# A change to a kernel

A Trainium2 kernel in raw Bass. Each change is traced through the code before it is run; then its result is given, and at the end why.

## The inputs

The reference program's inputs, by name, type and shape:

~~~text
x: float32 [3125, 256]
src: int32 [50000]
dst: int32 [50000]
L0_gnn_weight: float32 [256, 256]
L0_gnn_attn_l: float32 [4, 64]
L0_gnn_attn_r: float32 [4, 64]
L0_ffn_attention_mask: float32 [8, 1, 1, 128]
L0_ffn_wr: float32 [256, 1]
L0_ffn_br: float32 [1]
L0_ffn_w1: float32 [256, 1024]
L0_ffn_b1: float32 [1024]
L0_ffn_w2: float32 [1024, 256]
L0_ffn_b2: float32 [256]
L1_gnn_W: float32 [256, 256]
L1_gnn_b: float32 [256]
L1_ffn_W_fx: float32 [256, 512]
L1_ffn_b_fx: float32 [512]
L1_ffn_W_x: float32 [256, 512]
L1_ffn_b_x: float32 [512]
L1_ffn_W_slice: float32 [64, 64]
L1_ffn_b_slice: float32 [64]
L1_ffn_W_q: float32 [64, 64]
L1_ffn_W_k: float32 [64, 64]
L1_ffn_W_v: float32 [64, 64]
L1_ffn_W_out: float32 [512, 256]
L1_ffn_b_out: float32 [256]
L1_ffn_temperature: float32 [1, 8, 1, 1]
L2_gnn_W: float32 [256, 256]
L2_gnn_b: float32 [256]
L2_ffn_router_w: float32 [8, 256]
L2_ffn_w1: float32 [8, 256, 256]
L2_ffn_b1: float32 [8, 256]
L2_ffn_w2: float32 [8, 256, 256]
L2_ffn_b2: float32 [8, 256]
L3_gnn_W: float32 [256, 8, 32]
L3_gnn_att_src: float32 [8, 32]
L3_gnn_att_dst: float32 [8, 32]
L3_gnn_bias: float32 [256]
L3_ffn_Wr: float32 [256, 8]
L3_ffn_br: float32 [8]
L3_ffn_W1: float32 [8, 256, 512]
L3_ffn_b1: float32 [8, 512]
L3_ffn_W2: float32 [8, 512, 256]
L3_ffn_b2: float32 [8, 256]
L3_ffn_gamma: float32 [256]
L3_ffn_beta: float32 [256]
~~~

## The kernel

This version passes the check below. Parts that the changes do not touch are left out, as marked.

~~~python
import concourse.bass as bass
from concourse import mybir
from contextlib import ExitStack
F32 = mybir.dt.float32
I32 = mybir.dt.int32
BF16 = mybir.dt.bfloat16
ALU = mybir.AluOpType
ACT = mybir.ActivationFunctionType
AX = mybir.AxisListType
ds = bass.ds
P = 128
D = 256
KB = D // P
N_NODES = 3125
N_EDGES = 50000
NT = (N_NODES + P - 1) // P
REST = N_NODES - (NT - 1) * P
CH = 5
NC = NT // CH
CW = CH * P
HALF = CW // 2
ROW = 264
ET = 392
SLOTS = 416
GRP = 8
NG = 4
# ... lines 27 to 29 left out
KSEL = 1561
# ... lines 31 to 34 left out
AHEAD = 5
def tiles_before(st):
    return NT * ORDER.index(st)
def rows_before(st):
    return NT * GNNS.index(st)
class Chain:
    def __init__(self, sem):
        self.sem, self.done, self.turn = sem, 0, 0
    def mark(self, ins):
        ins.then_inc(self.sem, 1)
        self.done += 1
    def sync(self, eng):
        eng.wait_ge(self.sem, self.turn + self.done)
    def step(self, eng, ins):
        self.mark(ins)
        self.sync(eng)
    def enter(self, i, per):
        self.turn, self.first = i * per, self.done
    def leave(self, n, per):
        assert self.done - self.first == per, (self.done - self.first, per)
        self.done, self.turn = self.first + n * per, 0
def build(nc, a, out):
    ctx = ExitStack()
    with ctx:
# ... lines 59 to 61 left out
        def sem(name):
            if name not in sems:
                sems[name] = ctx.enter_context(nc.semaphore(name))
            return sems[name]
        X = sb("X", [P, NT * D])
        ACC = sb("ACC", [P, NT * ROW])
        BIG = sb("BIG", [P, 12800])
        XS = sb("XS", [P, CH * D])
# ... lines 70 to 74 left out
        OH = sb("OH", [P, 2 * GRP * P])
        SRCI = sb("SRCI", [P, SLOTS + GRP * NG], I32)
        DREL = sb("DREL", [P, SLOTS + GRP * NG])
        IDX = sb("IDX", [P, NG * GRP], I32)
        WROW = sb("WROW", [1, 512], I32)
        IDENT = sb("IDENT", [P, P])
        ONES = sb("ONES", [P, P])
# ... lines 82 to 85 left out
        LOWER = sb("LOWER", [P, P])
# ... lines 87 to 93 left out
        T1 = sb("T1", [P, NT])
        T2 = sb("T2", [P, NT])
        DINV = sb("DINV", [P, NT])
        SMALL = sb("SMALL", [P, 6 * 200])
        IDN = sb("IDN", [P, 2 * NT], I32)
        SLI = sb("SLI", [P, 4], I32)
        SLF = sb("SLF", [P, 16])
        TMP = sb("TMP", [P, 2 * ROW])
        COEF = sb("COEF", [P, NT])
        CSTB = sb("CSTB", [P, 13 * D])
        B1 = sb("B1", [P, 16])
        PB = [ctx.enter_context(nc.psum_tensor(f"PB{i}", [P, 512], F32)) for i in range(8)]
        table = nc.dram_tensor("table", (NT * P, ROW), F32, kind="Internal").ap()
        wtab = nc.dram_tensor("wtab", (1, NT * P), F32, kind="Internal").ap()
        G = BIG[:, 0:BODY * ROW]
        RANKROW = BIG[:, 5120:5120 + NT * P]
        JUNK = BIG[:, 5120 + NT * P:5120 + 2 * NT * P]
        HT = BIG[:, 0:8 * CW]
# ... lines 112 to 117 left out
        ob = OH[:, 0:HB * P].bitcast(BF16)
        oa = TMP[:, 0:HB * NT].bitcast(BF16)
# ... lines 120 to 124 left out
        def tile(buf, t, w=D, stride=D):
            return buf[:, ds(t * stride, w)]
# ... lines 127 to 134 left out
        LBIAS = CSTB[:, 9 * D:11 * D]
        SWT = BIG[:, :]
        VW, MO, MM = ACC[0:64, 0:2048], ACC[0:64, 2048:3072], ACC[:, 4096:5120]
        TOKT = XS[:, 0:1024]
        NORM, RN, RNB, KT, VT = SW[0:1, 0:512], SW[0:1, 512:1024], SW[0:64, 512:1024], SW[0:64, 1024:1536], SW[0:64, 1536:2048]
        TOK, QT, ATT, ATTT = XT[0:64, 0:512], XT[0:64, 512:1024], SW[0:64, 0:512], SW[0:64, 2048:2560]
        ROUTER = CSTB[:, 12 * D:12 * D + 16]
        B2D = ACC[0:8 * CH, 0:CH * D]
        COMBW = SMALL[:, 960:960 + P]
        COMB = COMBW[:, 0:8 * CH]
        COMBT = SMALL[0:8 * CH, 800:800 + P]
        AD = SMALL[:, 0:16 * NT]
        OH4, OHT = WA, WB
        WHEAD = sb("WHEAD", [1, 512], I32)
# ... lines 149 to 154 stand in the diff
            sp.dma_start(dst2, a["dst"].rearrange("(p c) -> p c", p=P)).then_inc(sem("ld_dst"), 16)
            sp.wait_ge(sem("x_padded"), 1)
            sp.dma_start(X[:, 0:(NT - 1) * D].rearrange("p (t c) -> p t c", c=D),
                         a["x"][0:(NT - 1) * P, :].rearrange("(t p) c -> p t c", p=P)).then_inc(sem("ld_x"), 16)
            sp.dma_start(X[0:REST, (NT - 1) * D:NT * D], a["x"][(NT - 1) * P:N_NODES, :]).then_inc(sem("ld_x"), 16)
            with nc.allow_non_contiguous_dma(reason="edge index columns"):
                sp.dma_start(IDN[:, 0:NT], a["dst"][0:NT * P].rearrange("(t p) -> p t", p=P)).then_inc(sem("ld_idn"), 16)
# ... lines 162 to 164 left out
            sp.dma_start(CSTB[:, 0:D], a["L0_gnn_attn_l"].rearrange("h d -> (h d)").partition_broadcast(P)).then_inc(sem("ld_w0"), 16)
            sp.dma_start(CSTB[:, D:2 * D], a["L0_gnn_attn_r"].rearrange("h d -> (h d)").partition_broadcast(P)).then_inc(sem("ld_w0"), 16)
            def store_table(st):
                for c in range(NC):
                    sp.wait_ge(sem("rows"), rows_before(st) + AHEAD + (c + 1) * CH)
                    sp.dma_start(table[c * CW:(c + 1) * CW, :].rearrange("(t p) c -> p t c", p=P),
                                 ACC[:, c * CH * ROW:(c + 1) * CH * ROW].rearrange("p (t c) -> p t c", c=ROW)).then_inc(sem("table_stored"), 16)
                    sp.wait_ge(sem("table_stored"), (GNNS.index(st) * NC + c + 1) * 16)
# ... lines 173 to 177 left out
            sp.dma_start(CSTB[:, 2 * D:3 * D], a["L0_ffn_b2"].partition_broadcast(P)).then_inc(sem("ld_f0"), 16)
            sp.dma_start(CSTB[:, 3 * D:4 * D], a["L0_ffn_wr"].rearrange("a b -> (a b)").partition_broadcast(P)).then_inc(sem("ld_f0"), 16)
            sp.dma_start(SLF[:, 15:16], a["L0_ffn_br"].partition_broadcast(P)).then_inc(sem("ld_f0"), 16)
            sp.wait_ge(sem("f0_scoreT"), 1)
            sp.dma_start(wtab.rearrange("a (t p) -> (a t) p", p=P), TMP[0:NT, 0:P]).then_inc(sem("f0_wtab"), 16)
            sp.wait_ge(sem("f0_wtab"), 16)
            sp.dma_start(RANKROW, wtab.rearrange("a b -> (a b)").partition_broadcast(P)).then_inc(sem("f0_rankrow"), 16)
            for n, name in ((4, "L1_gnn_b"), (5, "L2_gnn_b"), (6, "L3_gnn_bias"), (7, "L3_ffn_gamma"), (8, "L3_ffn_beta")):
                sp.dma_start(CSTB[:, n * D:(n + 1) * D], a[name].partition_broadcast(P)).then_inc(sem("ld_bias"), 16)
# ... lines 187 to 217 left out
            sp.dma_start(CSTB[:, 0:D], a["L3_gnn_att_src"].rearrange("h d -> (h d)").partition_broadcast(P)).then_inc(sem("ld_w3"), 16)
            sp.dma_start(CSTB[:, D:2 * D], a["L3_gnn_att_dst"].rearrange("h d -> (h d)").partition_broadcast(P)).then_inc(sem("ld_w3"), 16)
# ... lines 220 to 223 left out
            for k in range(2):
# ... lines 225 to 232 left out
                sp.dma_start(CSTB[:, k * D:(k + 1) * D], one("L3_ffn_b2").rearrange("e c -> (e c)").partition_broadcast(P)).then_inc(sem("ld_f3"), 16)
            sp.wait_ge(sem("finished"), 1)
            sp.dma_start(out[0:(NT - 1) * P, :].rearrange("(t p) c -> p t c", p=P),
                         X[:, 0:(NT - 1) * D].rearrange("p (t c) -> p t c", c=D)).then_inc(sem("stored"), 16)
            sp.dma_start(out[(NT - 1) * P:N_NODES, :], X[0:REST, (NT - 1) * D:NT * D]).then_inc(sem("stored"), 16)
            sp.wait_ge(sem("stored"), 32)
        @block.gpsimd
        def _(g):
# ... lines 241 to 256 left out
            g.wait_ge(sem("table_stored"), 16 * NC)
            g.wait_ge(sem("ld_idn"), 32)
            for t in range(NT):
                g.indirect_dma_start(out=BIG[:, t * ROW:(t + 1) * ROW], out_offset=None, in_=table,
                                     in_offset=bass.IndirectOffsetOnAxis(ap=IDN[:, t:t + 1], axis=0)).then_inc(sem("g0_gathered"), 16)
                g.indirect_dma_start(out=ACC[:, t * ROW:(t + 1) * ROW], out_offset=None, in_=table,
                                     in_offset=bass.IndirectOffsetOnAxis(ap=IDN[:, NT + t:NT + t + 1], axis=0)).then_inc(sem("g0_gathered"), 16)
            def gather_slots(tb, st):
                g.wait_ge(sem("table_stored"), (GNNS.index(tb) + 1) * NC * 16)
# ... lines 266 to 268 left out
                with g.Fori(0, TURNS) as i:
                    for q in range(NG):
                        n = i * BODY + q * GRP
                        r = (q + 2) % NG
                        g.wait_ge(sem(f"{st}_mm"), BODY + n - GRP)
                        g.wait_ge(sem(f"{st}_ix"), i * NG + q + 1)
                        g.tensor_copy(IDX[:, r * GRP:(r + 1) * GRP], SRCI[:, ds(n + 2 * GRP, GRP)]).then_inc(sem(f"{st}_ix"), 1)
                        for k in range(q * GRP, (q + 1) * GRP):
                            g.indirect_dma_start(out=G[:, k * ROW:(k + 1) * ROW], out_offset=None, in_=table,
                                                 in_offset=bass.IndirectOffsetOnAxis(ap=IDX[:, k:k + 1], axis=0)).then_inc(sem(f"{st}_in{q}"), 16)
                g.wait_ge(sem(f"{st}_ix"), TURNS * NG + 2)
# ... lines 280 to 282 left out
            for k in range(GRP):
                g.indirect_dma_start(out=G[:, k * ROW:(k + 1) * ROW], out_offset=None, in_=table,
                                     in_offset=bass.IndirectOffsetOnAxis(ap=IDX[:, k:k + 1], axis=0)).then_inc(sem("a3_in0"), 16)
        @block.tensor
        def _(pe):
# ... lines 288 to 293 left out
            with pe.Fori(0, ET // (2 * HB)) as i:
# ... lines 295 to 302 left out
            pe.matmul(PB[6][:, 0:NT], ONES[:, :], T1[:, :], start=True, stop=True).then_inc(sem("totals"), 1)
# ... lines 304 to 309 left out
            def turn(st, c, j):
                n = c * CH + j
                pe.wait_ge(sem("xs"), tiles_before(st) + n + 1)
                pe.wait_ge(sem("xt"), tiles_before(st) + AHEAD + n + 1 - (1 if j == 0 else 2))
                for b in range(KB):
                    mm = pe.transpose(PB[j % 2][:, b * P:(b + 1) * P], XS[:, j * D + b * P:j * D + (b + 1) * P], IDENT[:, :])
                mm.then_inc(sem("tp"), 1)
            def project(st, width):
                pe.sem_inc(sem(f"{st}_mm"), AHEAD)
                with pe.Fori(0, NC) as c:
                    for j in range(CH):
                        turn(st, c, j)
                    for j in range(CH):
                        n = c * CH + j
                        pe.wait_ge(sem("xt"), tiles_before(st) + AHEAD + n + 1)
                        pe.wait_ge(sem("rows"), rows_before(st) + AHEAD + n + 1 - CH)
                        for b in range(KB):
                            mm = pe.matmul(PB[2 + j][:, 0:width], XT[:, b * CW + j * P:b * CW + (j + 1) * P],
                                           WG[:, b * GW:b * GW + width], start=(b == 0), stop=(b == KB - 1))
                        mm.then_inc(sem(f"{st}_mm"), 1)
            pe.wait_ge(sem("g0_weights"), 1)
# ... lines 331 to 339 stand in the diff
                        pe.wait_ge(sem(f"{st}_act"), AHEAD + n + 1 - 2)
                        for s in range(2):
                            for b in range(KB):
# ... lines 343 to 348 stand in the diff
                        pe.wait_ge(sem(f"{st}_out"), AHEAD + n + 1 - (1 if j == 0 else 2))
                        for h in range(8):
# ... lines 351 to 356 stand in the diff
            pe.wait_ge(sem("f0_scoreT"), 1)
            ffn("f0", WA, WB)
            def sum_slots(st, width):
                pe.sem_inc(sem(f"{st}_mm"), BODY)
                with pe.Fori(0, TURNS) as i:
                    for q in range(NG):
                        pe.wait_ge(sem(f"{st}_in{q}"), 16 * GRP * (i + 1))
                        pe.wait_ge(sem(f"{st}_oh"), i * NG + q + 1)
                        for k in range(GRP):
                            n = i * BODY + q * GRP + k
                            pe.wait_ge(sem(f"{st}_acc"), BODY + n + 1 - GRP)
                            pe.matmul(PB[k][:, 0:width], OH[:, ((q % 2) * GRP + k) * P:((q % 2) * GRP + k + 1) * P],
                                      G[:, (q * GRP + k) * ROW:(q * GRP + k) * ROW + width], start=True, stop=True).then_inc(sem(f"{st}_mm"), 1)
# ... lines 370 to 372 left out
            def slices(st):
# ... lines 374 to 385 left out
                for k in (4, 5):
                    pe.matmul(PB[k][:, :], ONES[:, :], TMP[:, 0:512], start=True, stop=False, skip_group_check=True)
                pe.matmul(PB[6][0:1, :], ONES[:, 0:1], TMP[:, 0:512], start=True, stop=False, skip_group_check=True)
                with pe.Fori(0, NC) as c:
                    for j in range(CH):
                        turn(st, c, j)
                    for j in range(CH):
                        n = c * CH + j
                        pe.wait_ge(sem("xt"), tiles_before(st) + AHEAD + n + 1)
# ... lines 395 to 399 left out
                    for j in range(CH):
# ... lines 401 to 403 left out
                        for b in range(KB):
                            pe.matmul(PB[4 + b][:, :], XS[:, j * D + b * P:j * D + (b + 1) * P], w, start=False, stop=False, skip_group_check=True)
# ... lines 406 to 410 left out
                for k in (4, 5):
                    pe.matmul(PB[k][:, :], ONES[:, :], TMP[:, 0:512], start=False, stop=True, skip_group_check=True)
                pe.matmul(PB[6][0:1, :], ONES[:, 0:1], TMP[:, 0:512], start=False, stop=True, skip_group_check=True).then_inc(sem(f"{st}_sums"), 1)
                pe.wait_ge(sem(f"{st}_norm"), 1)
                for h in range(8):
                    o = slice(h * 64, h * 64 + 64)
# ... lines 417 to 425 left out
                for h in range(8):
                    o = slice(h * 64, h * 64 + 64)
# ... lines 428 to 445 left out
                with pe.Fori(0, NC) as c:
# ... lines 447 to 455 left out
                    for j in range(CH):
                        n = c * CH + j
                        pe.wait_ge(sem(f"{st}_out"), AHEAD + n + 1 - (1 if j == 0 else 2))
# ... lines 459 to 465 left out
            def experts(st):
                pe.sem_inc(sem(f"{st}_hid"), AHEAD)
                with pe.Fori(0, NC) as c:
                    pe.wait_ge(sem(f"{st}_b2"), AHEAD + c)
                    for j in range(CH):
                        turn(st, c, j)
                    pe.wait_ge(sem("xt"), tiles_before(st) + AHEAD + c * CH + CH)
# ... lines 473 to 477 left out
                    def hidden(e):
                        for h in range(KB):
# ... lines 480 to 484 left out
                            mm.then_inc(sem(f"{st}_hid"), 1)
                    def outputs(e):
                        pe.wait_ge(sem(f"{st}_act"), AHEAD + (c * 8 + e) * 2 + 2)
                        for j in range(CH):
                            pe.wait_ge(sem(f"{st}_out"), AHEAD + (c * 8 + e) * CH + j + 1 - 2)
# ... lines 490 to 507 left out
            def sum_attended(st):
                regs = [pe.alloc_register(f"{st}_win{k}") for k in range(GRP)]
                def turned(g, r, first):
                    pe.wait_ge(sem(f"{st}_oh"), g + 1)
                    for s in range(2):
                        if not first:
                            pe.wait_ge(sem(f"{st}_tpc"), 2 * g + s - 1)
                        for k in range(4):
                            o = (r * GRP + s * 4 + k) * P
                            mm = pe.transpose(PB[4 + s][:, k * P:(k + 1) * P], OH4[:, o:o + P], IDENT[:, :])
                        mm.then_inc(sem(f"{st}_turned"), 1)
                def terms(g, r, n0):
                    pe.wait_ge(sem(f"{st}_tpc"), 2 * g + 2)
                    pe.wait_ge(sem(f"{st}_z"), g)
                    pe.load(regs, WHEAD[0:1, ds(n0, GRP)] if not isinstance(n0, int) else WHEAD[0:1, n0:n0 + GRP])
                    for k in range(GRP):
                        w = pe.snap(regs[k], min_val=0, max_val=(NT - 1) * 8)
                        mm = pe.matmul(PB[6 + r % 2][:, k * 16:k * 16 + 16].rearrange("p (a h) -> p a h", a=2), OHT[:, ((r % 2) * GRP + k) * P:((r % 2) * GRP + k + 1) * P],
                                       AD.rearrange("p (a n) -> p a n", a=2)[:, :, ds(w, 8)], start=True, stop=True)
                    mm.then_inc(sem(f"{st}_ad"), 1)
                pe.sem_inc(sem(f"{st}_mm"), BODY)
                turned(0, 0, True)
                pe.wait_ge(sem("g3_ad"), 1)
                turned(1, 1, False)
                terms(0, 0, 0)
# ... lines 533 to 542 stand in the diff
                                      G[:, (q * GRP + k) * ROW:(q * GRP + k + 1) * ROW], start=True, stop=True).then_inc(sem(f"{st}_mm"), 1)
            pe.wait_ge(sem("g3_weights"), 1)
            project("g3", 272)
            pe.wait_ge(sem("g3_umax"), 1)
            pe.transpose(PB[0][0:8, 0:P], SMALL[:, 800:808], IDENT[:, :]).then_inc(sem("g3_uT"), 1)
            pe.wait_ge(sem("g3_udiag"), 1)
            pe.matmul(PB[0][:, 0:8], ONES[0:8, :], SMALL[0:8, 816:824], start=True, stop=True).then_inc(sem("g3_u"), 1)
            sum_attended("a3")
            pe.wait_ge(sem("f3_stats"), 1)
            for b in range(KB):
                for t in range(NT):
                    pe.matmul(PB[b][:, 0:1], X[:, t * D + b * P:t * D + (b + 1) * P], RSTD[:, t:t + 1], start=(t == 0), stop=False)
# ... lines 555 to 558 left out
            for b in range(KB):
                mm = pe.matmul(PB[2][:, 0:8], OH[:, b * P:(b + 1) * P], WR[:, b * 8:b * 8 + 8], start=(b == 0), stop=(b == KB - 1))
# ... lines 561 to 564 left out
        def _(act):
# ... lines 566 to 568 left out
            def ln_root(st):
                act.wait_ge(sem("var"), ORDER.index(st) + 1)
                act.activation(T1[:, :], VAR[:, :], ACT.Sqrt).then_inc(sem("std"), 1)
            def to_xt(st, c, j):
                act.wait_ge(sem("tp"), tiles_before(st) + AHEAD + c * CH + j + 1)
                act.activation(XT[:, :].rearrange("p (b n) -> p b n", b=KB)[:, :, j * P:(j + 1) * P],
                               PB[j % 2][:, 0:D].rearrange("p (b n) -> p b n", b=KB), ACT.Copy).then_inc(sem("xt"), 1)
            def project(st):
                with act.Fori(0, NC) as c:
                    for j in range(CH):
                        act.wait_ge(sem(f"{st}_mm"), AHEAD + c * CH + j + 1 - CH)
# ... lines 580 to 595 stand in the diff
            act.activation(ADS[:, 0:4 * NT], ADS[:, 0:4 * NT], ACT.Exp).then_inc(sem("g0_exp"), 1)
            ln_root("f0")
            act.wait_ge(sem("f0_scoreP"), 1)
            act.activation(TMP[0:NT, 0:P], PB[2][0:NT, 0:P], ACT.Copy).then_inc(sem("f0_scoreT"), 1)
            ffn("f0", ACT.Gelu_apprx_tanh)
            ln_root("g1")
            project("g1")
            def slices(st):
                act.sem_inc(sem(f"{st}_swt"), AHEAD)
                with act.Fori(0, NC) as c:
                    for j in range(CH):
                        act.wait_ge(sem(f"{st}_lg"), AHEAD + c * CH + j + 1 - CH)
                        to_xt(st, c, j)
                    for j in range(CH):
# ... lines 610 to 612 left out
                        act.activation(w, w, ACT.Exp).then_inc(sem(f"{st}_exp"), 1)
# ... lines 614 to 617 left out
                act.activation(ATT, ATT, ACT.Exp, scale=0.125).then_inc(sem(f"{st}_exp2"), 1)
                act.sem_inc(sem(f"{st}_ob"), AHEAD)
                with act.Fori(0, NC) as c:
# ... lines 621 to 626 left out
            def to_swt(st, n):
                act.wait_ge(sem(f"{st}_tok"), AHEAD + n + 1)
                act.activation(SWT.rearrange("p (b n) -> p b n", b=4)[:, :, ds(n * P, P)], PB[7][:, :].rearrange("p (b n) -> p b n", b=4),
# ... lines 630 to 637 left out
            with act.Fori(0, NC) as c:
                act.wait_ge(sem(f"{st}_hid"), AHEAD + c * 16)
                for j in range(CH):
                    to_xt(st, c, j)
                act.wait_ge(sem(f"{st}_sub"), c + 1)
                act.activation(COMB, COMB, ACT.Exp).then_inc(sem(f"{st}_exp"), 1)
                for h in range(16):
                    act.wait_ge(sem(f"{st}_hid"), AHEAD + c * 16 + h + 1)
                    for s in range(2):
                        ins = act.activation(HT[:, (h % 4) * CW + s * HALF:(h % 4) * CW + (s + 1) * HALF], PB[2 + 2 * (h % 2) + s][:, 0:HALF],
                                             ACT.Gelu, bias=B1[:, h:h + 1])
                    ins.then_inc(sem(f"{st}_act"), 1)
# ... lines 650 to 657 left out
            def exps(g, r):
                act.wait_ge(sem(f"{st}_z"), g + 2)
                act.activation(G[:, r * GRP * ROW:(r + 1) * GRP * ROW].rearrange("p (k c) -> p k c", c=ROW)[:, :, D:D + 8],
                               TMP[:, (r % 2) * 64:(r % 2 + 1) * 64].rearrange("p (k h) -> p k h", k=GRP), ACT.Exp).then_inc(sem(f"{st}_exp"), 1)
# ... lines 662 to 664 left out
            with act.Fori(0, TURNS) as i:
                for q in range(NG):
# ... lines 667 to 678 left out
            act.activation(T1[:, :], VAR[:, :], ACT.Sqrt).then_inc(sem("std"), 1)
        @block.vector
        def _(v):
            line = dvec
            v.sem_inc(sem("rows"), AHEAD)
            v.memset(X[:, (NT - 1) * D:NT * D], 0.0).then_inc(sem("x_padded"), 1)
# ... lines 685 to 694 left out
            with v.Fori(0, ET // (2 * HB)) as i:
                for r in range(2):
# ... lines 697 to 700 left out
                    v.tensor_tensor(oa[:, r * HB * NT:(r + 1) * HB * NT].rearrange("p (k n) -> p k n", k=HB),
                                    IOTAB[:, 0:NT].unsqueeze(1).to_broadcast([P, HB, NT]),
                                    dhib[:, ds(i * 2 * HB + r * HB, HB)].unsqueeze(2).to_broadcast([P, HB, NT]),
                                    ALU.is_equal).then_inc(sem("h_onehot"), 1)
            v.wait_ge(sem("hist"), 1)
            v.tensor_copy(T1[:, :], PB[7][:, 0:NT]).then_inc(sem("hist_sb"), 1)
# ... lines 707 to 728 left out
            for k in range(4):
                ins = v.tensor_scalar(slot_dstf[:, k * P:(k + 1) * P], slot_dstf[:, k * P:(k + 1) * P], SLF[:, k:k + 1], None, ALU.subtract)
            ins.then_inc(sem("slot_rows"), 1)
# ... lines 732 to 738 left out
            def ln_stats(st):
                with v.Fori(0, NT) as t:
                    v.bn_stats(tile(ST6, t, 6, 6), tile(X, t)).then_inc(sem("bn"), 1)
                moments(st)
            def moments(st):
                v.wait_ge(sem("bn"), tiles_before(st) + NT)
# ... lines 745 to 752 left out
                v.scalar_tensor_tensor(VAR[:, :], T2[:, :], 1.0 / D, T1[:, :], ALU.mult, ALU.add).then_inc(sem("var"), 1)
                v.wait_ge(sem("std"), ORDER.index(st) + 1)
                line.step(v, v.reciprocal(RSTD[:, :], T1[:, :]))
# ... lines 756 to 758 left out
            def ln_apply(st, c, j, keep):
                t = c * CH + j
                v.wait_ge(sem("tp"), tiles_before(st) + AHEAD + t + 1 - CH)
                v.tensor_scalar(XS[:, j * D:(j + 1) * D], tile(X, t), MEAN[:, ds(t, 1)], RSTD[:, ds(t, 1)],
                                ALU.subtract, ALU.mult).then_inc(sem("xs"), 1)
                if keep:
                    line.mark(v.tensor_scalar(tile(X, t), tile(X, t), ONEP[:, ds(t, 1)], NMR[:, ds(t, 1)], ALU.mult, ALU.add))
            def attention_columns(dst, left, right, w, done):
                for b in range(KB):
                    for k, vec in ((0, left), (1, right)):
                        line.step(v, v.tensor_tensor(TMP[:, 0:D], WG[:, b * GW:b * GW + D], vec, ALU.mult))
                        line.step(v, v.tensor_reduce(dst(b, k), TMP[:, 0:D].rearrange("p (h d) -> p h d", h=w), AX.X, ALU.add))
# ... lines 771 to 776 left out
            attention_columns(lambda b, k: WG[:, b * GW + D + 4 * k:b * GW + D + 4 * k + 4], CSTB[:, 0:D], CSTB[:, D:2 * D], 4, "g0_weights")
            def project(st, width, scaled):
                with v.Fori(0, NC) as c:
                    for j in range(CH):
                        ln_apply(st, c, j, False)
                    for j in range(CH):
                        t = c * CH + j
                        v.wait_ge(sem(f"{st}_mm"), AHEAD + t + 1)
                        if scaled:
                            ins = v.tensor_scalar(tile(ACC, t, width, ROW), PB[2 + j][:, 0:width], DINV[:, ds(t, 1)], None, ALU.mult)
                        else:
                            ins = v.tensor_copy(tile(ACC, t, min(width, ROW), ROW), PB[2 + j][:, 0:min(width, ROW)])
                            if width > ROW:
                                ins = v.tensor_copy(AD[:, ds(t * 8, 8)], PB[2 + j][:, ROW:width])
                        ins.then_inc(sem("rows"), 1)
            project("g0", ROW, False)
            v.wait_ge(sem("g0_gathered"), 16 * 2 * NT)
            heads = lambda buf: buf.rearrange("p (t c) -> p t c", c=ROW)
            al = ADS[:, 0:4 * NT].rearrange("p (t h) -> p t h", h=4)
            z2 = SMALL[:, 200:200 + 4 * NT].rearrange("p (t h) -> p t h", h=4)
            line.step(v, v.tensor_tensor(al, heads(ACC[:, :])[:, :, D:D + 4], heads(BIG[:, 0:NT * ROW])[:, :, D + 4:D + 8], ALU.add))
            line.step(v, v.tensor_scalar(z2, al, 0.01, None, ALU.mult))
            line.step(v, v.tensor_tensor(al, al, z2, ALU.max))
            line.step(v, v.tensor_reduce(T1[:, :], al, AX.X, ALU.max))
            v.tensor_tensor(al, al, T1[:, :].unsqueeze(2).to_broadcast([P, NT, 4]), ALU.subtract).then_inc(sem("g0_logit"), 1)
            v.wait_ge(sem("g0_exp"), 1)
            line.step(v, v.tensor_reduce(T1[:, :], al, AX.X, ALU.add))
            line.step(v, v.reciprocal(T2[:, :], T1[:, :]))
            line.step(v, v.tensor_tensor(T2[:, :], T2[:, :], MASK[:, :], ALU.mult))
            line.step(v, v.tensor_tensor(al, al, T2[:, :].unsqueeze(2).to_broadcast([P, NT, 4]), ALU.mult))
            per = 3
            with v.Fori(0, NT) as t:
                line.enter(t, per)
                line.step(v, v.tensor_tensor(TMP[:, 0:D].rearrange("p (h d) -> p h d", h=4), tile(BIG, t, D, ROW).rearrange("p (h d) -> p h d", h=4),
                                             ADS[:, ds(t * 4, 4)].unsqueeze(2).to_broadcast([P, 4, 64]), ALU.mult))
                line.step(v, v.tensor_reduce(TMP[:, D:D + 64], TMP[:, 0:D].rearrange("p (h d) -> p d h", h=4), AX.X, ALU.add))
                line.mark(v.tensor_tensor(tile(X, t).rearrange("p (h d) -> p h d", h=4), tile(X, t).rearrange("p (h d) -> p h d", h=4),
                                          TMP[:, D:D + 64].unsqueeze(1).to_broadcast([P, 4, 64]), ALU.add))
            line.leave(NT, per)
            line.sync(v)
            ln_stats("f0")
            v.wait_ge(sem("ld_f0"), 16 * 6)
            per = 2
            with v.Fori(0, NT) as t:
                line.enter(t, per)
                line.step(v, v.tensor_scalar(TMP[:, 0:D], tile(X, t), MEAN[:, ds(t, 1)], RSTD[:, ds(t, 1)], ALU.subtract, ALU.mult))
                line.step(v, v.scalar_tensor_tensor(TMP[:, D:2 * D], TMP[:, 0:D], 1.0, CSTB[:, 3 * D:4 * D], ALU.mult, ALU.mult, accum_out=T1[:, ds(t, 1)]))
            line.leave(NT, per)
            line.sync(v)
# ... lines 826 to 859 stand in the diff
                    v.tensor_tensor(OH[:, half * GRP * P:(half + 1) * GRP * P].rearrange("p (k n) -> p k n", k=GRP),
                                    IOTA[:, :].unsqueeze(1).to_broadcast([P, GRP, P]),
                                    DREL[:, ds(first, GRP)].unsqueeze(2).to_broadcast([P, GRP, P]), ALU.is_equal).then_inc(sem(f"{st}_oh"), 1)
                onehot(0, 0)
                regs = [v.alloc_register(f"{st}_row{k}") for k in range(GRP)]
                with v.Fori(0, TURNS) as i:
                    for q in range(NG):
# ... lines 867 to 869 left out
                        v.load(regs, WROW[0:1, ds(n0, GRP)])
                        for k in range(GRP):
                            row = v.snap(regs[k], min_val=0, max_val=(NT - 1) * ROW)
                            v.wait_ge(sem(f"{st}_mm"), BODY + n0 + k + 1)
                            v.wait_ge(sem(f"{st}_acc"), BODY + n0 + k)
                            dst = ACC[:, ds(row, width)]
# ... lines 876 to 879 left out
            def gcn(st, sums, bias):
                ln_stats(st)
                project(st, D, True)
                v.wait_ge(sem("table_stored"), (GNNS.index(st) + 1) * NC * 16)
                v.wait_ge(sem("rows"), rows_before(st) + AHEAD + NT)
                sum_slots(sums, D)
                per = 2
                v.wait_ge(sem("ld_bias"), 16 * 5)
                with v.Fori(0, NT) as t:
                    line.enter(t, per)
                    line.step(v, v.scalar_tensor_tensor(TMP[:, 0:D], tile(ACC, t, D, ROW), DINV[:, ds(t, 1)], bias, ALU.mult, ALU.add))
                    line.step(v, v.scalar_tensor_tensor(tile(X, t), TMP[:, 0:D], 0.0, tile(X, t), ALU.max, ALU.add))
                line.leave(NT, per)
                line.sync(v)
            gcn("g1", "a1", CSTB[:, 4 * D:5 * D])
# ... lines 895 to 897 left out
            line.mark(v.tensor_copy(BXR.rearrange("p (h n) -> p h n", h=8), BX.unsqueeze(2).to_broadcast([64, 8, P])))
            line.mark(v.memset(TMP[:, 0:512], 0.0))
# ... lines 900 to 905 left out
            line.mark(v.tensor_tensor(g8(WXS[:, 0:512]), g8(PB[0][:, :]), rt, ALU.mult))
            line.mark(v.tensor_tensor(g8(WXS[:, 512:1024]), g8(PB[1][:, :]), rt, ALU.mult))
# ... lines 908 to 911 left out
            per = 3 * CH
            with v.Fori(0, NC) as c:
                line.enter(c, per)
                for j in range(CH):
                    v.wait_ge(sem(f"{st}_tok"), AHEAD + c * CH + j + 1 - CH)
                    ln_apply(st, c, j, False)
                def shift(j):
# ... lines 919 to 923 left out
                    line.step(v, v.tensor_reduce(SMALL[:, j * 8:j * 8 + 8], g8(w), AX.X, ALU.max))
                    v.tensor_tensor(g8(w), g8(w), SMALL[:, j * 8:j * 8 + 8].unsqueeze(2).to_broadcast([P, 8, 64]), ALU.subtract).then_inc(sem(f"{st}_sub"), 1)
                def normalise(j):
# ... lines 927 to 929 left out
                    v.wait_ge(sem(f"{st}_exp"), n + 1)
                    line.step(v, v.tensor_reduce(sm, g8(w), AX.X, ALU.add))
                    line.step(v, v.reciprocal(sm, sm))
                    v.tensor_scalar(sm, sm, MASK[:, ds(n, 1)], None, ALU.mult).then_inc(sem(f"{st}_rs"), 1)
# ... lines 934 to 969 left out
            for k in range(4):
                line.mark(v.tensor_copy(MM[0:64, k * D:(k + 1) * D], PB[k][0:64, 0:D]))
                ins = v.tensor_copy(MO[:, k * D:(k + 1) * D], PB[k][0:64, D:2 * D])
            ins.then_inc(sem(f"{st}_mout"), 1)
            v.sem_inc(sem(f"{st}_out"), AHEAD)
            with v.Fori(0, NC) as c:
                for j in range(CH):
                    n = c * CH + j
                    v.wait_ge(sem(f"{st}_y"), AHEAD + n + 1)
                    v.tensor_tensor(tile(X, n), tile(X, n), PB[4 + j % 2][:, 0:D], ALU.add).then_inc(sem(f"{st}_out"), 1)
            v.wait_ge(sem(f"{st}_out"), AHEAD + NT)
# ... lines 981 to 993 left out
            v.memset(ACC[:, 0:CH * D], 0.0).then_inc(sem(f"{st}_b2zero"), 1)
            ln_stats(st)
            v.wait_ge(sem("ld_m2"), 16 * 9)
            v.sem_inc(sem(f"{st}_out"), AHEAD)
# ... lines 998 to 1003 left out
            per = CH + 22
            with v.Fori(0, NC) as c:
# ... lines 1006 to 1009 left out
                line.step(v, v.tensor_reduce(BEST, r8(PB[1][:, 0:8 * CH]), AX.X, ALU.max))
                v.tensor_tensor(r8(COMB), r8(PB[1][:, 0:8 * CH]), wide(BEST), ALU.subtract).then_inc(sem(f"{st}_sub"), 1)
                v.wait_ge(sem(f"{st}_exp"), c + 1)
                line.step(v, v.tensor_reduce(TOT, r8(COMB), AX.X, ALU.add))
# ... lines 1014 to 1025 left out
                for e in range(8):
                    for j in range(CH):
                        n = (c * 8 + e) * CH + j
                        v.wait_ge(sem(f"{st}_y"), n + 1)
                        v.wait_ge(sem(f"{st}_out"), AHEAD + n + 1 - CH)
                        v.scalar_tensor_tensor(tile(X, c * CH + j), PB[6 + (e * CH + j) % 2][:, 0:D], COMB[:, j * 8 + e:j * 8 + e + 1], tile(X, c * CH + j),
                                               ALU.mult, ALU.add).then_inc(sem(f"{st}_out"), 1)
# ... lines 1033 to 1035 left out
                v.wait_ge(sem(f"{st}_out"), AHEAD + (c + 1) * 8 * CH)
                for k in range(3):
                    w = min(512, CH * D - k * 512)
                    xx = X[:, ds(c * CH * D + k * 512, w)]
                    ins = v.tensor_tensor(xx, xx, PB[k][:, 0:w], ALU.add)
                ins.then_inc(sem(f"{st}_b2"), 1)
                v.wait_ge(sem(f"{st}_b2"), AHEAD + c + 1)
            line.leave(NC, per)
# ... lines 1044 to 1048 left out
            attention_columns(lambda b, k: WG[:, b * GW + D + 8 * k:b * GW + D + 8 * k + 8], CSTB[:, 0:D], CSTB[:, D:2 * D], 8, "g3_weights")
# ... lines 1050 to 1052 left out
            line.step(v, v.tensor_reduce(UM, ACC[:, :].rearrange("p (t c) -> p c t", c=ROW)[:, D:D + 8, :], AX.X, ALU.max))
            v.sem_inc(sem(f"{st}_umax"), 1)
            v.wait_ge(sem(f"{st}_uT"), 1)
            line.step(v, v.tensor_reduce(SMALL[0:8, 808:809], PB[0][0:8, 0:P], AX.X, ALU.max))
# ... lines 1057 to 1064 left out
            v.wait_ge(sem("table_stored"), (GNNS.index(st) + 1) * NC * 16)
            line.step(v, v.memset(ACC[:, :], 0.0))
# ... lines 1067 to 1069 left out
            def onehot(r, first):
                v.tensor_tensor(OH4[:, r * GRP * P:(r + 1) * GRP * P].rearrange("p (k n) -> p k n", k=GRP),
                                IOTA[:, :].unsqueeze(1).to_broadcast([P, GRP, P]),
                                DREL[:, ds(first, GRP)].unsqueeze(2).to_broadcast([P, GRP, P]), ALU.is_equal).then_inc(sem(f"{st}_oh"), 1)
            def logits(g, r, gathered):
                v.wait_ge(sem(f"{st}_in{r}"), gathered)
                v.wait_ge(sem(f"{st}_ad"), g + 1)
                rows = G[:, r * GRP * ROW:(r + 1) * GRP * ROW].rearrange("p (k c) -> p k c", c=ROW)
                terms = PB[6 + r % 2][:, 0:16 * GRP].rearrange("p (k c) -> p k c", c=16)
                z, low = r8(TMP[:, (r % 2) * 64:(r % 2 + 1) * 64]), r8(TMP[:, 128:192])
                line.step(v, v.tensor_tensor(z, rows[:, :, D:D + 8], terms[:, :, 0:8], ALU.add))
# ... lines 1081 to 1097 stand in the diff
                line.enter(i, per * NG)
                for q in range(NG):
                    g = i * NG + q
# ... lines 1101 to 1111 stand in the diff
                        dst = ACC[:, ds(row, ROW)]
                        v.tensor_tensor(dst, dst, PB[k % 4][:, 0:ROW], ALU.add).then_inc(sem(f"{st}_acc"), 1)
            line.leave(TURNS, per * NG)
            v.wait_ge(sem(f"{st}_acc"), BODY + SLOTS)
            for r in regs:
                v.free_register(r)
            DEN = SMALL[:, 400:400 + 8 * NT]
            line.step(v, v.tensor_scalar(h8(DEN), ACC[:, :].rearrange("p (t c) -> p t c", c=ROW)[:, :, D:D + 8], 1e-16, None, ALU.add))
            line.step(v, v.reciprocal(DEN, DEN))
            per = 3
            with v.Fori(0, NT) as t:
                line.enter(t, per)
                line.step(v, v.tensor_tensor(TMP[:, 0:D].rearrange("p (h d) -> p h d", h=8), tile(ACC, t, D, ROW).rearrange("p (h d) -> p h d", h=8),
                                             DEN[:, ds(t * 8, 8)].unsqueeze(2).to_broadcast([P, 8, 32]), ALU.mult))
                line.step(v, v.tensor_tensor(TMP[:, 0:D], TMP[:, 0:D], CSTB[:, 6 * D:7 * D], ALU.add))
                line.step(v, v.scalar_tensor_tensor(tile(X, t), TMP[:, 0:D], 0.0, tile(X, t), ALU.max, ALU.add))
            line.leave(NT, per)
# ... lines 1129 to 1131 left out
            v.tensor_reduce(SMALL[:, 0:1], NMR[:, :], AX.X, ALU.add).then_inc(sem(f"{st}_stats"), 1)
            v.wait_ge(sem(f"{st}_mean"), 1)
            for b in range(KB):
                ins = v.tensor_scalar(OH[:, b * P:(b + 1) * P], ONES[:, :], PB[b][:, 0:1], 1.0 / N_NODES, ALU.mult, ALU.mult)
            ins.then_inc(sem(f"{st}_meanb"), 1)
# ... lines 1137 to 1139 left out
            def softmax8(n):
                line.step(v, v.tensor_reduce(S1, R, AX.X, ALU.max))
                v.tensor_scalar(R, R, S1, None, ALU.subtract).then_inc(sem(f"{st}_sub"), 1)
                v.wait_ge(sem(f"{st}_exp"), n)
                line.step(v, v.tensor_reduce(S1, R, AX.X, ALU.add))
# ... lines 1145 to 1148 left out
            line.step(v, v.tensor_scalar(P2, R, float(N_NODES), None, ALU.mult))
# ... lines 1150 to 1157 left out
            for k, F in ((0, F1), (1, F2)):
                line.step(v, v.tensor_tensor(W8, F, IOTA[:, 0:8], ALU.mult))
                line.step(v, v.tensor_reduce(SMALL[:, 42 + k:43 + k], W8, AX.X, ALU.add))
            v.tensor_copy(CHOSEN[:, :], SMALL[0:1, 42:44]).then_inc(sem(f"{st}_chosen"), 1)
            v.tensor_scalar(SMALL[:, 48:49], B2_, B1_, None, ALU.subtract).then_inc(sem(f"{st}_sub"), 1)
            v.wait_ge(sem(f"{st}_exp"), 3)
            line.step(v, v.tensor_scalar(SMALL[:, 49:50], SMALL[:, 48:49], 1.0, None, ALU.add))
            line.step(v, v.reciprocal(SMALL[:, 50:51], SMALL[:, 49:50]))
            line.step(v, v.tensor_tensor(SMALL[:, 51:52], SMALL[:, 48:49], SMALL[:, 50:51], ALU.mult))
            v.wait_ge(sem("ld_f3"), 16 * 8)
            for k in range(2):
                w = WB[:, k * 1024:(k + 1) * 1024]
                line.mark(v.tensor_scalar(w, w, SMALL[:, 50 + k:51 + k], None, ALU.mult))
            line.step(v, v.tensor_scalar(CSTB[:, 0:D], CSTB[:, 0:D], SMALL[:, 50:51], None, ALU.mult))
# ... lines 1172 to 1193 stand in the diff
                line.enter(t, per)
                o = tile(ACC, t, D, ROW)
                line.step(v, v.tensor_scalar(TMP[:, 0:D], o, MEAN[:, ds(t, 1)], RSTD[:, ds(t, 1)], ALU.subtract, ALU.mult))
                line.step(v, v.tensor_tensor(TMP[:, 0:D], TMP[:, 0:D], CSTB[:, 7 * D:8 * D], ALU.mult))
                line.step(v, v.tensor_tensor(TMP[:, 0:D], TMP[:, 0:D], CSTB[:, 8 * D:9 * D], ALU.add))
                line.step(v, v.tensor_tensor(tile(X, t), tile(X, t), TMP[:, 0:D], ALU.add))
            line.leave(NT, per)
# ... lines 1201 to 1223 left out
~~~

## The check

Each version is built for the chip and then run in the instruction-level simulator with its race detector on. The run must end, and the outputs must be finite and agree with the reference within bounds. A version can fail by a data race, a semaphore race, a deadlock, NaN or inf, wrong values, a read of memory that it has not written, or a refusal by the build. The simulator fills memory that was never written with NaN and refuses most reads of bytes that still belong to an earlier tile.

## Change 1, to the kernel above

~~~diff
--- before.py
+++ after.py
@@ -149,6 +149,10 @@
         WR, BR = CSTB[:, 12 * D + 16:12 * D + 32], CSTB[:, 12 * D + 32:12 * D + 40]
         CHOSEN = sb("CHOSEN", [1, 2], I32)
         dvec = Chain(sem("dve_line"))
+        def chunks(eng, body):
+            with eng.Fori(0, NC - 1) as c:
+                body(c, True)
+            body(NC - 1, False)
         block = ctx.enter_context(nc.Block())
         @block.sync
         def _(sp):
@@ -331,9 +335,7 @@
             project("g0", ROW)
             def ffn(st, w1, w2):
                 pe.sem_inc(sem(f"{st}_hid"), AHEAD)
-                with pe.Fori(0, NC) as c:
-                    for j in range(CH):
-                        turn(st, c, j)
+                def body(c, more):
                     pe.wait_ge(sem("xt"), tiles_before(st) + AHEAD + c * CH + CH)
                     for h in range(8):
                         n = c * 8 + h
@@ -343,6 +345,9 @@
                                 mm = pe.matmul(PB[2 + 2 * (h % 2) + s][:, 0:HALF], w1[:, b * 1024 + h * P:b * 1024 + (h + 1) * P],
                                                XT[:, b * CW + s * HALF:b * CW + (s + 1) * HALF], start=(b == 0), stop=(b == KB - 1))
                         mm.then_inc(sem(f"{st}_hid"), 1)
+                    if more:
+                        for j in range(CH):
+                            turn(st, c + 1, j)
                     pe.wait_ge(sem(f"{st}_act"), AHEAD + c * 8 + 8)
                     for j in range(CH):
                         n = c * CH + j
@@ -351,6 +356,9 @@
                             mm = pe.matmul(PB[6 + j % 2][:, 0:D], HT[:, h * CW + j * P:h * CW + (j + 1) * P], w2[:, h * D:(h + 1) * D],
                                            start=(h == 0), stop=(h == 7))
                         mm.then_inc(sem(f"{st}_y"), 1)
+                for j in range(CH):
+                    turn(st, 0, j)
+                chunks(pe, body)
             pe.wait_ge(sem("f0_score"), 1)
             pe.transpose(PB[2][0:NT, 0:P], COEF[:, :], IDENT[:, :]).then_inc(sem("f0_scoreP"), 1)
             pe.wait_ge(sem("ld_f0"), 16 * 6)
@@ -533,10 +541,11 @@
                 with pe.Fori(0, TURNS) as i:
                     for q in range(NG):
                         g = i * NG + q
-                        turned(g + 2, (q + 2) % NG, False)
                         terms(g + 1, q + 1, (g + 1) * GRP)
                         pe.wait_ge(sem(f"{st}_scaled"), g + 1)
                         for k in range(GRP):
+                            if k == 4:
+                                turned(g + 2, (q + 2) % NG, False)
                             n = i * BODY + q * GRP + k
                             pe.wait_ge(sem(f"{st}_acc"), BODY + n + 1 - 4)
                             pe.matmul(PB[k % 4][:, 0:ROW], OH4[:, (q * GRP + k) * P:(q * GRP + k + 1) * P],
@@ -580,16 +589,19 @@
                         to_xt(st, c, j)
             def ffn(st, func):
                 act.sem_inc(sem(f"{st}_act"), AHEAD)
-                with act.Fori(0, NC) as c:
-                    act.wait_ge(sem(f"{st}_hid"), AHEAD + c * 8)
-                    for j in range(CH):
-                        to_xt(st, c, j)
+                def body(c, more):
                     for h in range(8):
                         act.wait_ge(sem(f"{st}_hid"), AHEAD + c * 8 + h + 1)
                         k = 2 + 2 * (h % 2)
                         for s in range(2):
                             ins = act.activation(HT[:, h * CW + s * HALF:h * CW + (s + 1) * HALF], PB[k + s][:, 0:HALF], func, bias=B1[:, h:h + 1])
                         ins.then_inc(sem(f"{st}_act"), 1)
+                    if more:
+                        for j in range(CH):
+                            to_xt(st, c + 1, j)
+                for j in range(CH):
+                    to_xt(st, 0, j)
+                chunks(act, body)
             ln_root("g0")
             project("g0")
             act.wait_ge(sem("g0_logit"), 1)
@@ -826,34 +838,39 @@
             line.mark(v.tensor_scalar(T2[:, :], MASK[:, :], BIG_NUM, -BIG_NUM, ALU.mult, ALU.add))
             line.step(v, v.tensor_scalar(T1[:, :], T1[:, :], SLF[:, 15:16], None, ALU.add))
             v.tensor_tensor(COEF[:, :], T1[:, :], T2[:, :], ALU.add).then_inc(sem("f0_score"), 1)
-            v.wait_ge(sem("f0_rankrow"), 16)
             SC = SMALL[:, 400:400 + 3 * NT]
             line.step(v, v.memset(SC, 0.0))
-            for t in range(NT):
-                line.step(v, v.tensor_scalar(JUNK[:, t * P:NT * P], RANKROW[:, t * P:NT * P], COEF[:, t:t + 1], 0.0, ALU.is_gt, ALU.add, accum_out=SC[:, t:t + 1]))
-                if t:
-                    line.step(v, v.tensor_scalar(JUNK[:, 0:t * P], RANKROW[:, 0:t * P], COEF[:, t:t + 1], 0.0, ALU.is_ge, ALU.add, accum_out=SC[:, NT + t:NT + t + 1]))
-                line.step(v, v.scalar_tensor_tensor(OH[:, 0:P], RANKROW[:, t * P:(t + 1) * P], COEF[:, t:t + 1], LOWER[:, :], ALU.is_equal, ALU.mult,
-                                                 accum_out=SC[:, 2 * NT + t:2 * NT + t + 1]))
-            line.sync(v)
-            line.step(v, v.tensor_tensor(T1[:, :], SC[:, 0:NT], SC[:, NT:2 * NT], ALU.add))
-            line.step(v, v.tensor_tensor(T1[:, :], T1[:, :], SC[:, 2 * NT:3 * NT], ALU.add))
-            line.step(v, v.tensor_scalar(T1[:, :], T1[:, :], float(KSEL), None, ALU.is_lt))
-            line.step(v, v.tensor_tensor(COEF[:, :], T1[:, :], COEF[:, :], ALU.mult))
+            NODE_SCORE = SMALL[:, 500:500 + NT]
+            line.step(v, v.tensor_copy(NODE_SCORE, COEF[:, :]))
+            def coefficients(c):
+                for t in range(c * CH, (c + 1) * CH):
+                    score = NODE_SCORE[:, t:t + 1]
+                    line.mark(v.tensor_scalar(JUNK[:, t * P:NT * P], RANKROW[:, t * P:NT * P], score, 0.0, ALU.is_gt, ALU.add, accum_out=SC[:, t:t + 1]))
+                    if t:
+                        line.mark(v.tensor_scalar(JUNK[:, 0:t * P], RANKROW[:, 0:t * P], score, 0.0, ALU.is_ge, ALU.add, accum_out=SC[:, NT + t:NT + t + 1]))
+                    line.step(v, v.scalar_tensor_tensor(OH[:, 0:P], RANKROW[:, t * P:(t + 1) * P], score, LOWER[:, :], ALU.is_equal, ALU.mult,
+                                                        accum_out=SC[:, 2 * NT + t:2 * NT + t + 1]))
+                cs = slice(c * CH, (c + 1) * CH)
+                line.step(v, v.tensor_tensor(T1[:, cs], SC[:, 0:NT][:, cs], SC[:, NT:2 * NT][:, cs], ALU.add))
+                line.step(v, v.tensor_tensor(T1[:, cs], T1[:, cs], SC[:, 2 * NT:3 * NT][:, cs], ALU.add))
+                line.step(v, v.tensor_scalar(T1[:, cs], T1[:, cs], float(KSEL), None, ALU.is_lt))
+                line.step(v, v.tensor_tensor(COEF[:, cs], T1[:, cs], NODE_SCORE[:, cs], ALU.mult))
             v.sem_inc(sem("f0_out"), AHEAD)
-            per = 2 * CH
-            with v.Fori(0, NC) as c:
-                line.enter(c, per)
-                for j in range(CH):
-                    ln_apply("f0", c, j, True)
+            for j in range(CH):
+                ln_apply("f0", 0, j, True)
+            for c in range(NC):
+                if c + 1 < NC:
+                    for j in range(CH):
+                        ln_apply("f0", c + 1, j, True)
+                if c == 0:
+                    v.wait_ge(sem("f0_rankrow"), 16)
+                coefficients(c)
                 for j in range(CH):
                     t = c * CH + j
                     v.wait_ge(sem("f0_y"), t + 1)
                     v.tensor_tensor(TMP[:, (j % 2) * D:(j % 2 + 1) * D], PB[6 + j % 2][:, 0:D], CSTB[:, 2 * D:3 * D], ALU.add).then_inc(sem("f0_out"), 1)
                     v.wait_ge(sem("f0_out"), AHEAD + t + 1)
-                    line.mark(v.scalar_tensor_tensor(tile(X, t), TMP[:, (j % 2) * D:(j % 2 + 1) * D], COEF[:, ds(t, 1)], tile(X, t), ALU.mult, ALU.add))
-            line.leave(NC, per)
-            line.sync(v)
+                    line.step(v, v.scalar_tensor_tensor(tile(X, t), TMP[:, (j % 2) * D:(j % 2 + 1) * D], COEF[:, t:t + 1], tile(X, t), ALU.mult, ALU.add))
             def sum_slots(st, width):
                 v.sem_inc(sem(f"{st}_acc"), BODY)
                 def onehot(half, first):
@@ -1081,17 +1098,19 @@
                 line.step(v, v.tensor_scalar(low, z, 0.2, None, ALU.mult))
                 line.step(v, v.tensor_tensor(z, z, low, ALU.max))
                 v.tensor_tensor(z, z, terms[:, :, 8:16], ALU.subtract).then_inc(sem(f"{st}_z"), 1)
-            def scale(g, r):
-                v.wait_ge(sem(f"{st}_exp"), g + 1)
-                for k in range(GRP):
+            def scale(g, r, first, count):
+                if first == 0:
+                    v.wait_ge(sem(f"{st}_exp"), g + 1)
+                for k in range(first, first + count):
                     row = G[:, (r * GRP + k) * ROW:(r * GRP + k + 1) * ROW]
                     chans = row[:, 0:D].rearrange("p (h d) -> p h d", h=8)
                     ins = v.tensor_tensor(chans, chans, row[:, D:D + 8].unsqueeze(2).to_broadcast([P, 8, 32]), ALU.mult)
-                ins.then_inc(sem(f"{st}_scaled"), 1)
+                if first + count == GRP:
+                    ins.then_inc(sem(f"{st}_scaled"), 1)
             for r in range(3):
                 onehot(r, r * GRP)
             logits(0, 0, 16 * GRP)
-            scale(0, 0)
+            scale(0, 0, 0, GRP)
             regs = [v.alloc_register(f"{st}_row{k}") for k in range(GRP)]
             per = 3
             with v.Fori(0, TURNS) as i:
@@ -1101,11 +1120,12 @@
                     n0 = i * BODY + q * GRP
                     v.wait_ge(sem(f"{st}_mm"), BODY + n0)
                     onehot((q + 3) % NG, n0 + 3 * GRP)
-                    logits(g + 1, (q + 1) % NG, 16 * GRP * (i + 1 + (q + 1) // NG))
                     v.load(regs, WROW[0:1, ds(n0, GRP)])
                     for k in range(GRP):
-                        if k == 4:
-                            scale(g + 1, (q + 1) % NG)
+                        if k == 2:
+                            logits(g + 1, (q + 1) % NG, 16 * GRP * (i + 1 + (q + 1) // NG))
+                        elif k > 3:
+                            scale(g + 1, (q + 1) % NG, (k - 4) * 2, 2)
                         row = v.snap(regs[k], min_val=0, max_val=(NT - 1) * ROW)
                         v.wait_ge(sem(f"{st}_mm"), BODY + n0 + k + 1)
                         v.wait_ge(sem(f"{st}_acc"), BODY + n0 + k)
@@ -1172,22 +1192,25 @@
             v.scalar_tensor_tensor(CSTB[:, 0:D], CSTB[:, D:2 * D], SMALL[:, 51:52], CSTB[:, 0:D], ALU.mult, ALU.add).then_inc(sem(f"{st}_weights"), 1)
             v.wait_ge(sem(f"{st}_weights"), 1)
             v.sem_inc(sem(f"{st}_out"), AHEAD)
+            for j in range(CH):
+                ln_apply(st, 0, j, False)
             per = CH
-            with v.Fori(0, NC) as c:
-                line.enter(c, per)
-                for j in range(CH):
-                    ln_apply(st, c, j, False)
+            def body(c, more):
                 for j in range(CH):
                     t = c * CH + j
                     o = tile(ACC, t, D, ROW)
                     v.wait_ge(sem(f"{st}_y"), t + 1)
-                    v.wait_ge(sem("xs"), tiles_before(st) + t + 1)
                     v.tensor_tensor(TMP[:, 0:D], PB[6 + j % 2][:, 0:D], XS[:, j * D:(j + 1) * D], ALU.add).then_inc(sem(f"{st}_out"), 1)
                     v.wait_ge(sem(f"{st}_out"), AHEAD + t + 1)
+                    if more:
+                        ln_apply(st, c + 1, j, False)
                     line.step(v, v.tensor_tensor(o, TMP[:, 0:D], CSTB[:, 0:D], ALU.add))
                     v.bn_stats(tile(ST6, t, 6, 6), o).then_inc(sem("bn"), 1)
-            line.leave(NC, per)
-            line.sync(v)
+            with v.Fori(0, NC - 1) as c:
+                line.enter(c, per)
+                body(c, True)
+            line.leave(NC - 1, per)
+            body(NC - 1, False)
             moments("n3")
             per = 4
             with v.Fori(0, NT) as t:
~~~

### Trace

1. The diff, hunk by hunk.
   - Helper `chunks(eng, body)`: a loop over `NC - 1` trips, then `body(NC - 1, False)`.
   - PE `ffn`: the `turn` calls for chunk 0 come first. Those for chunk c+1 sit between the hidden matmuls and the output matmuls. Touches PB0/1, PB2-5, PB6/7, `xs`, `xt`, `tp`, `hid`, `y`.
   - PE `sum_attended`: `turned(g + 2, ...)` moves from before `terms` to k == 4. Touches PB4/5, `oh`, `tpc`.
   - Activation `ffn`: `to_xt(c + 1)` after the eight gelus; the `hid` wait at chunk start goes. Touches XT, HT.
   - Vector f0: the ranking is split per chunk (`coefficients`), new `NODE_SCORE` in SMALL 500:525, `ln_apply` one chunk ahead, the loop unrolled.
   - Vector a3: `scale` in slices of two, `logits` at k == 2.
   - Vector f3: `ln_apply` of the next chunk follows each output tile; the `xs` wait goes.

2. Constants: NT = 25, CH = 5, NC = 5, CW = 640, AHEAD = 5, GRP = 8, NG = 4. `chunks` runs c = 0..3 and then 4, so each chunk runs once.

3. f0, XT reuse. Can Activation overwrite XT while hidden matmuls read it? For c = 0, `to_xt(st, 1, j)` follows the wait `hid >= 5 + 0 + 7 + 1 = 13`, which is the eighth hidden matmul. The Trainium skill's TensorE page says matmuls start and complete in program order, so all eight have read XT. For chunk 0 the removed `hid` wait is replaced by `to_xt`'s own `tp` wait, whose transposes come after every earlier PE reader. XT closes.

4. f0, HT reuse. Gelus of chunk 1 write HT, which output matmuls of chunk 0 read. They wait `hid >= 14`, and that hidden matmul stands after the outputs of chunk 0 in PE's stream. In-order completion closes it. HT is BIG 0:5120; RANKROW is 5120:8320 and JUNK 8320:11520, so ranking now overlapping with the gelus touches other bytes.

5. f0, progress. Does PE's early `turn(1, j)` ever lack its input? Vector runs `ln_apply("f0", 0, j)`, then at c = 0 `ln_apply("f0", 1, j)`, before any `f0_y` wait. The chunk-1 call waits for `tp` of chunk 0 tile j, which PE gives at its start. A middle trip, c = 2: Vector's chunk 3 waits for `tp` of chunk 2, made in PE's body(1) before its outputs. At c = 4 neither side turns anything. Supply leads demand, so f0 proceeds.

6. f0, data. `NODE_SCORE` is copied from COEF after the memset's step; the COEF write is earlier on the same engine. A wait on the later memset stands for it if Vector completes in order, and the passing loop already reads the kept X of tile 4 behind nothing but a wait on a later Vector instruction. COEF columns are overwritten only after `f0_rankrow`, which follows the PE transpose of COEF and the DMA from TMP. Within one t the two JUNK writes are disjoint (t*P: and :t*P), and the `step` syncs before the next t. SC ends at column 475, below 500. Every `SC` column of the chunk is written or zeroed before being added. f0 holds.

7. a3. PE at g = 0: `terms(1)` needs `tpc >= 4`, copies of `turned(0)` and `turned(1)` from the prologue, and `z >= 1`. Then k = 0..3 run, then `turned(2)` needs `oh >= 3`, given by three prologue onehots, and `tpc >= 3` and 4. Vector at k = 2 waits `ad >= 2`, from `terms(1)`, already issued before PE's matmuls. At k = 4 `scale(1, 1, 0, 2)` waits `exp >= 2`. If Activation takes the copies of `turned(2)` first, those need only PE's matmuls 0..3, whose `acc` waits reach BODY + 0, so no ring forms. The slices cover k = 0,1 / 2,3 / 4,5 / 6,7, and `scaled` rises once at the last. `per = 3` still matches the steps in `logits`. The remaining Activation lines are left out.

8. f3. The printed lines that wait on `{st}_y`, with `PB[6 + j % 2]`, are the other consumer of the `ffn` shape, at st = f3. PE's call for f3 is among lines 561 to 564, left out. The banks, `y` and `out` match the edited `ffn`.

9. f3, first trip, same question as step 5. Vector's prologue does `ln_apply(st, 0, j)` five times, so `xs` reaches `tiles_before + 5`. `body(0, True)` then begins `v.wait_ge(sem(f"{st}_y"), t + 1)`, with t = 0: `f3_y >= 1`. Only after that wait and the output add does it reach `if more: ln_apply(st, c + 1, j, False)`, which would raise `xs` to `tiles_before + 6`.

10. PE in body(0): the hidden matmuls run, `hid` rises by 8, then `turn(st, 1, 0)` executes `pe.wait_ge(sem("xs"), tiles_before(st) + n + 1)` with n = 5: `tiles_before + 6`. The output matmuls that do `mm.then_inc(sem(f"{st}_y"), 1)` come after all five turns in PE's program.

11. Can anything else break the ring? `f3_y` has no AHEAD credit in the consumer (`t + 1`, not `AHEAD + t + 1`), and among the printed lines only the output matmuls raise it. `xs` is raised only by `ln_apply`. Activation after its eight gelus waits in `to_xt(st, 1, 0)` for `tp`, which PE has not produced. PE waits for Vector's sixth f3 normalisation, Vector waits for PE's first f3 output. The ring closes on every schedule at c = 0. f0 avoids it because there `ln_apply` of c+1 precedes the `f0_y` waits; f3 keeps XS for the residual add and so normalises late.

12. Forecast. No earlier fault was found in f0 or a3, and the f3 ring does not depend on timing. The kernel is expected to stop in f3 with PE in `turn(st, 1, 0)` on `xs`, Vector on `f3_y >= 1` and Activation on `tp`. The residual doubt is the left-out PE call for f3.

Verdict before the run: it deadlocks (chance of passing: 3 in 100).

### Result

The version deadlocked.

~~~text
DeadlockException: Deadlock detected!
simulate(): machine quiescent with 7 timeline(s) still parked — deadlock:
  Core 0: PE waits for DVE, DVE waits for PE.
  The program has branches, so an instruction said to be still to come may never run.
  Core 0: PE is stuck at I-3405 (RegisterAlu, just before kernel.py:319): xs (Sem164) is 180 and must be >= 181. DVE I-8348 (TensorScalarPtr, kernel.py:774) would add 1, but comes 4 instructions after I-8337, where DVE is stuck; 4 more instructions would add to it.
  Core 0: DVE is stuck at I-8337 (TensorTensor, kernel.py:1203): f3_y (Sem230) is 0 and must be >= 1. PE I-3450 (Matmult, kernel.py:356) would add 1, but comes 27 instructions after I-3405, where PE is stuck; 9 more instructions would add to it.
  Core 0: PL is stuck at I-8655 (EventSemaphore, just after kernel.py:288): barrier_Pool_Activation_PE_DVE_SP_gather (Sem96) is 0 and must be >= 4. PE I-8648 (Drain, just after kernel.py:356) would add 1, but comes 140 instructions after I-3405, where PE is stuck; 3 more instructions would add to it.
  Core 0: SP is stuck at I-224 (DMACopy, kernel.py:239): finished (Sem129) is 0 and must be >= 1. DVE I-8640 (Memset, kernel.py:1225) would add 1, but comes 101 instructions after I-8337, where DVE is stuck.
  Core 0: ACT is stuck at I-4297 (Activation, kernel.py:583): tp (Sem154) is 185 and must be >= 186. PE I-3408 (Matmult, kernel.py:319) would add 1, but comes 2 instructions after I-3405, where PE is stuck; 4 more instructions would add to it.
~~~

## Trying a fix

Step 11 found this ring: PE in `turn` needs `xs` 181 but has 180, DVE needs `f3_y` 1 but has 0, ACT needs `tp` 186 but has 185. Each turn must follow the output of its own tile, since XS also holds that tile's residual.

~~~diff
--- before.py
+++ after.py
@@ -346,7 +346,4 @@
                                                XT[:, b * CW + s * HALF:b * CW + (s + 1) * HALF], start=(b == 0), stop=(b == KB - 1))
                         mm.then_inc(sem(f"{st}_hid"), 1)
-                    if more:
-                        for j in range(CH):
-                            turn(st, c + 1, j)
                     pe.wait_ge(sem(f"{st}_act"), AHEAD + c * 8 + 8)
                     for j in range(CH):
@@ -357,4 +354,6 @@
                                            start=(h == 0), stop=(h == 7))
                         mm.then_inc(sem(f"{st}_y"), 1)
+                        if more:
+                            turn(st, c + 1, j)
                 for j in range(CH):
                     turn(st, 0, j)
~~~

Output j raises `y`, Vector frees XS slot j and normalises the next chunk's tile, and only then does PE turn it. Activation has finished its gelus by then, so its XT copies can answer. In f0 the `tp` that Vector's next trip needs still arrives before that trip's outputs. Counts and banks are unchanged. A race in the reordered a3, or a detail in the left-out f3 calls, could still show; that risk looks small. Chance of passing: 88 in 100.

The patched version passed the check.

The run confirms that the ring is gone, on the simulator and not on a chip. The patch cures it, but in `f0` it adds order that was not needed: PE's five turns no longer all precede the outputs, an overlap given up, and turn j now follows output j. "Each turn must follow the output of its own tile" is too strong: what `f3` needs, as long as the residual stays in `XS`, is that the next chunk's turn j follows this chunk's output j. Saving the residual outside `XS` and normalising the next chunk before the `f3_y` waits would also do. No run tested the `a3` hunks alone.

## Why change 1 failed

The rule comes from the code: a wait is met only if some engine can reach its increment. In the passing kernel PE turned a chunk's five tiles at the start of that chunk, and Vector called `ln_apply` for them before its `f3_y` waits.

A chip would hang as well: the waits depend on no timing, and the Trainium skill's page on debugging hangs names an unsatisfiable set of semaphore waits as a cause.

The trace in hindsight. The forecast was right, and steps 9 to 11 decided it.

Step 8 rested on the left-out PE call for f3. The message settles that doubt, since it shows PE stuck in `turn` with the `f3_y` increment still to come. Step 7 rested partly on left-out Activation lines, and step 6 on a condition about Vector completing in order. The patched version keeps Vector's f0 code and the a3 hunks and passed the check, which does not settle the chip.

To carry over. When a shared helper is software-pipelined so that one engine asks for the next chunk before it delivers the current output, check at each caller, tile by tile, that before the producer issues the tile asked for it waits on no output that stands after the request in the asking engine's program, counting the semaphores for the first trip.
